# Routed expert FFN, random-feature linear attention, second routed expert FFN

A Trainium2 kernel in raw Bass, and a series of changes to it. Each change is traced through the code, then its result is given.

The kernel normalises 8 batches of 512 rows, routes each row to an expert slot in DRAM, runs the experts, applies linear attention with exponential features batch by batch, and repeats the routed experts. Each engine has its own program, and `steps` can unroll first and last iterations around a `Fori` loop whose body covers two steps. In the attention phase the tensor engine's `attend` works on three batches at once: it projects batch n, finishes batch n - 1, and computes routing logits for batch n - 2. Row buffers such as `x1` alternate by parity, while `a_xn`, `a_rs`, `qk` and the eight PSUM banks are reused every batch. Order between engines comes from semaphores whose thresholds are mostly written as functions of the step number n.

## The inputs

The reference program's inputs, by name, type and shape:

~~~text
L0_attn_x: float32 [8, 512, 256]
L0_attn_Wq: float32 [256, 256]
L0_attn_bq: float32 [256]
L0_attn_Wk: float32 [256, 256]
L0_attn_bk: float32 [256]
L0_attn_Wv: float32 [256, 256]
L0_attn_bv: float32 [256]
L0_attn_Wo: float32 [256, 256]
L0_attn_bo: float32 [256]
L0_attn_R: float32 [16, 16]
L0_ffn_wg: float32 [256, 8]
L0_ffn_w1: float32 [8, 256, 1024]
L0_ffn_b1: float32 [8, 1024]
L0_ffn_w2: float32 [8, 1024, 256]
L0_ffn_b2: float32 [8, 256]
~~~

## The kernel

This version passes the check below. Parts that the changes do not touch are left out, as marked.

~~~python
from contextlib import ExitStack
import concourse.bass as bass
from concourse import mybir
F32 = mybir.dt.float32
BF16 = mybir.dt.bfloat16
F16 = mybir.dt.float16
I32 = mybir.dt.int32
ALU = mybir.AluOpType
ACT = mybir.ActivationFunctionType
AX = mybir.AxisListType
P = 128
HEAD_DIM = 16
EPS_LN = 1e-5
EPS_Z = 1e-8
CAPACITY_FACTOR = 1.25
FAR = 1.0e6
C_GATE, C_ID, C_SHIFT, C_RSTD, EXTRA = 0, 1, 2, 3, 4
W_SCALE, H_SCALE = 64.0, 8.0
def macaron_kernel(nc, x, Wq, bq, Wk, bk, Wv, bv, Wo, bo, R, wg, w1, b1, w2, b2, out):
    NBAT, SEQ, D = x.shape
    E, _, F = w1.shape
    T = NBAT * SEQ
    KD = D // P
    NJ = SEQ // P
    FM = F // P
    CAP = int(CAPACITY_FACTOR * T / E)
    NS = CAP // P
    HALF = CAP // 2
    SLOTS = E * CAP
    ROW = D + EXTRA
    QSCALE = 1.0 / float(HEAD_DIM) ** 0.5
    GT, ID, SHIFT, RSTD = D + C_GATE, D + C_ID, D + C_SHIFT, D + C_RSTD
    x_rows = x.rearrange("b s d -> (b s) d")
    out_rows = out.rearrange("b s d -> (b s) d")
    x1_rows = nc.dram_tensor("x1_rows", [T, D], F32).ap()
    routed = [nc.dram_tensor(f"routed{i}", [SLOTS, ROW], F32).ap() for i in range(2)]
    after_ffn = [x1_rows, out_rows]
    with ExitStack() as ctx:
        def sb(name, shape, dt=F32):
            return ctx.enter_context(nc.sbuf_tensor(name, shape, dt))
        def sem(name):
            return ctx.enter_context(nc.semaphore(name))
        def sem2(name):
            return [sem(f"{name}_even"), sem(f"{name}_odd")]
# ... lines 45 to 101 left out
        def half_precision(words):
            halves = words.bitcast(F16)
            n = halves.shape[-1] // 2
            return [halves[:, i * n:(i + 1) * n] for i in range(2)]
# ... lines 106 to 115 left out
        y_idx = [sb(f"y_idx{i}", [P, NS], I32) for i in range(2)]
        x1 = [sb(f"x1_{i}", [P, NJ, D]) for i in range(2)]
        a_st = sb("a_st", [P, NJ, 6])
        a_mv = sb("a_mv", [P, NJ, 2])
        a_rs = sb("a_rs", [P, NJ, 2])
        a_xn = sb("a_xn", [P, NJ, D])
        a_xT_hi = sb("a_xT_hi", [P, KD, SEQ], F16)
        a_xT_lo = sb("a_xT_lo", [P, KD, SEQ], F16)
        spare = arena
        assert FM * CAP >= (2 * KD + 3 * KD) * SEQ
        def in_spare(block, n):
            return spare[:, block * SEQ:(block + n) * SEQ].rearrange("p (k t) -> p k t", k=n)
# ... lines 128 to 137 left out
        def in_rows(block):
            return spare_rows[:, block * NJ * D:(block + 1) * NJ * D]
# ... lines 140 to 143 left out
        NH = P // HEAD_DIM
# ... lines 145 to 147 left out
        ps = ctx.enter_context(nc.psum_tensor("ps", [P, 8, 512], F32))
        def feat_banks(b):
            return ps[:, b:b + 2, :]
        OUT_BANKS = [(2 + i, 3 * i, min(3, NJ * KD - 3 * i)) for i in range((NJ * KD + 2) // 3)]
        def tok_banks(b):
            return ps[:, b:b + 2, :].rearrange("p b (j d) -> p (b j) d", d=D)
# ... lines 154 to 175 left out
        s_rid = sem("s_rid")
        s_rxn = sem("s_rxn")
        s_rtp = sem("s_rtp")
        s_rxhi = sem("s_rxhi")
# ... lines 180 to 227 left out
        s_ash = sem("s_ash")
        s_axn = sem("s_axn")
        s_xb = sem("s_xb")
        s_atp = sem("s_atp")
        s_axhi = sem("s_axhi")
        s_axlo = sem("s_axlo")
        s_qkps = sem("s_qkps")
        s_qk = sem("s_qk")
        s_qk2 = sem("s_qk2")
        s_vps = sem("s_vps")
        s_v = sem("s_v")
# ... lines 239 to 255 left out
        LOGITS, COUNTS = [3, 6], [2, 7]
        T_BANKS = [6, 7, 0]
        N_CONST = 13
        ALL_ROUTED = 16 * NJ * NBAT // 2
        ALL_SLOTS = 16 * NS * E // 2
        def steps(eng, first, loop_from, loop_to, last, body):
            for n in range(first, loop_from):
                body(n, n // 2, n)
            with eng.Fori(0, (loop_to - loop_from) // 2) as i:
                for u in range(2):
                    body(loop_from + u + 2 * i, (loop_from + u) // 2 + i, loop_from + u)
            for n in range(loop_to, last):
                body(n, n // 2, n)
        def route_rows(r):
            return rows_first[:, r, :, :] if r < NBAT else rows[r % 2]
        def route_xn(r):
            return xn_first[r % 4] if r < NBAT else r_xn[r % 2]
        def route_mv(r):
            return mv_first[:, r, :, :] if r < NBAT else r_mv[r % 2]
        def route_xT(r):
            return xT_first if r < NBAT and r % 2 == 0 else [r_xT_hi[:, :, :], r_xT_lo[:, :, :]]
        def route_bank(r):
            return 0 if r < NBAT and r % 2 == 0 else 4
        def route_idx(r):
            return idx_first[:, r, :] if r < NBAT else r_idx[r % 2]
        QK_ORDER = [1, 2, 0, 3]
        block = ctx.enter_context(nc.Block())
        @block.sync
        def _(sp):
            def load_rows(n):
                sp.dma_start(rows_first[:, n, :, 0:D],
                             x_rows[n * SEQ:(n + 1) * SEQ, :].rearrange("(j p) d -> p j d", p=P)
                             ).then_inc(s_rx[n], 16)
            def fill(ph):
                sp.dma_start(routed[ph].rearrange("(n p) d -> p n d", p=P),
                             filler[:, :, :].to_broadcast([P, SLOTS // P, ROW])).then_inc(s_fill[ph], 16)
            def load_weights(n, h, r):
                e = n - (r // E) * E
                if r >= 2:
                    sp.wait_ge(s_w1lo, KD * (n - 1))
                sp.dma_start(w1_sb[r % 2][:, :, :],
                             w1[bass.ds(e, 1), :, :].rearrange("e (k p) f -> p (e k) f", p=P)
                             ).then_inc(s_w1[r % 2], 16)
                if r >= 2:
                    sp.wait_ge(s_w2lo, 2 * (n - 1))
                sp.dma_start(w2_sb[r % 2][:, :, :],
                             w2[bass.ds(e, 1), :, :].rearrange("e (m p) d -> p (e m) d", p=P)
                             ).then_inc(s_w2[r % 2], 16)
            def load_slots(n, h, r):
                ph = r // E
                if r >= 2:
                    sp.wait_ge(s_yrow, NS * (n - 1))
                    sp.wait_ge(s_yid, n - 1)
                sp.dma_start(xe[r % 2][:, :, :],
                             routed[ph][bass.ds((n - ph * E) * CAP, CAP), :].rearrange("(s p) d -> p s d", p=P)
                             ).then_inc(s_xe[r % 2], 16)
            def load_both(n, h, r):
                load_weights(n, h, r)
                load_slots(n, h, r)
            load_rows(0)
            load_rows(1)
            for i, w in enumerate((Wq, Wk, Wv, Wo)):
                sp.dma_start(w_raw[:, i, :, :], w.rearrange("(m p) d -> p m d", p=P)).then_inc(s_wload, 16)
            sp.dma_start(bias_rows[0:E * FM, :], b1.rearrange("e (m p) -> (e m) p", p=P)).then_inc(s_wload, 16)
            for i, b in enumerate((bq, bk)):
                lo = E * FM + i * KD
                sp.dma_start(bias_rows[lo:lo + KD, :], b.rearrange("(m p) -> m p", p=P)).then_inc(s_wload, 16)
# ... lines 323 to 325 left out
            sp.wait_ge(s_const, N_CONST)
            fill(0)
            load_weights(0, 0, 0)
            load_weights(1, 0, 1)
            sp.dma_start(bv_sb[:, 0, :], bv.rearrange("(a d) -> a d", a=1).to_broadcast([P, D])).then_inc(s_bload, 16)
            sp.dma_start(bo_sb[:, 0, :], bo.rearrange("(a d) -> a d", a=1).to_broadcast([P, D])).then_inc(s_bload, 16)
            sp.dma_start(b2_sb[:, :, :].rearrange("p e d -> p (e d)"),
                         b2.rearrange("(a e) d -> a (e d)", a=1).to_broadcast([P, E * D])).then_inc(s_bload, 16)
            sp.wait_ge(s_rzero, 1)
            for hd in range(P // HEAD_DIM):
                at = slice(hd * HEAD_DIM, (hd + 1) * HEAD_DIM)
                sp.dma_start(r_heads[at, at], R).then_inc(s_rload, 16)
            sp.wait_ge(s_rscat_first, 16 * NJ * NBAT)
            load_slots(0, 0, 0)
            load_slots(1, 0, 1)
            sp.dma_start(x1_rows, x_rows).then_inc(s_base, 16)
            fill(1)
            steps(sp, 2, 2, E, E, load_both)
            def load_x1(n, h, r):
                if r >= 2:
                    sp.wait_ge(s_axn, n - 1)
                    sp.wait_ge(s_xb, n - 1)
                sp.dma_start(x1[r % 2][:, :, :],
                             x1_rows[bass.ds(n * SEQ, SEQ), :].rearrange("(j p) d -> p j d", p=P)
                             ).then_inc(s_ax[r % 2], 16)
            def store_x2(n, h, r):
                sp.wait_ge(s_x2, n + 1)
                sp.dma_start(out_rows[bass.ds(n * SEQ, SEQ), :].rearrange("(j p) d -> p j d", p=P),
                             rows[r % 2][:, :, 0:D]).then_inc(s_keep[r % 2], 16)
            for q in s_yscat:
                sp.wait_ge(q, ALL_SLOTS)
            load_x1(0, 0, 0)
            load_x1(1, 0, 1)
            load_weights(E, E // 2, E)
            load_weights(E + 1, E // 2, E + 1)
            def attention_traffic(n, h, r):
                load_x1(n, h, r)
                store_x2(n - 2, h - 1, r - 2)
            steps(sp, 2, 2, NBAT, NBAT, attention_traffic)
            store_x2(NBAT - 2, NBAT // 2 - 1, NBAT - 2)
            store_x2(NBAT - 1, NBAT // 2 - 1, NBAT - 1)
# ... lines 367 to 376 left out
        def _(pool):
# ... lines 378 to 407 left out
            def route_rstd(n, h, r):
                at = route_mv(r)[:, :, 1:2]
                pool.wait_ge(s_rvar, n + 1)
                pool.tensor_tensor(at, at, eps[:, :, None], ALU.add).then_inc(s_rve, 1)
                pool.wait_ge(s_rve, n + 1)
                pool.tensor_tensor(route_rows(r)[:, :, RSTD:RSTD + 1], at, exponent[:, :, None],
                                   ALU.pow).then_inc(s_rrs, 1)
            def route_scatter(n, h, r):
# ... lines 416 to 434 left out
            def w2_high(n, h, r):
                pool.wait_ge(s_w2[r % 2], 16 * (h + 1))
                if r >= 1:
                    pool.wait_ge(s_y, NS * n)
                pool.sem_inc(s_split_go, 1)
                for i in range(2):
                    nc.gpsimd.tensor_scalar(w2_hi[:, i * FM // 2:(i + 1) * FM // 2, :],
                                            w2_sb[r % 2][:, i * FM // 2:(i + 1) * FM // 2, :],
                                            W_SCALE, None, ALU.mult).then_inc(s_w2hi, 1)
            def slots_out(n, h, r):
                ph = r // E
                pool.wait_ge(s_yid, n + 1)
                for s in range(NS):
                    pool.wait_ge(s_yrow, NS * n + s + 1)
                    pool.sem_inc(s_scatter_go, 1)
                    pool.indirect_dma_start(after_ffn[ph],
                                            bass.IndirectOffsetOnAxis(ap=y_idx[r % 2][:, s:s + 1], axis=0),
                                            y_rows[r % 2][:, s, :], None, bounds_check=T - 1,
                                            oob_is_err=False).then_inc(s_yscat[r % 2], 16)
                if r % E != E - 1:
                    w2_high(n + 1, h if r % 2 == 0 else h + 1, r + 1)
            w2_high(0, 0, 0)
            pool.wait_ge(s_base, 16)
            steps(pool, 0, 0, E - 2, E, slots_out)
            def add_bo(n, h, r):
                pool.wait_ge(s_ax[r % 2], 16 * (h + 1))
                if r >= 2:
                    pool.wait_ge(s_x2, n - 1)
                pool.tensor_tensor(xb[r % 2][:, :, :], x1[r % 2][:, :, :],
                                   bo_sb[:, :, :].to_broadcast([P, NJ, D]), ALU.add).then_inc(s_xb, 1)
            def norm_rstd(n, h, r):
                at = a_mv[:, :, 1:2]
                pool.wait_ge(s_avar, n + 1)
                pool.tensor_tensor(at, at, eps[:, :, None], ALU.add).then_inc(s_ave, 1)
                pool.wait_ge(s_ave, n + 1)
                if r >= 1:
                    pool.wait_ge(s_axn, n)
                pool.tensor_tensor(a_rs[:, :, 1:2], at, exponent[:, :, None], ALU.pow).then_inc(s_ars, 1)
            def attend(n, h, r):
                hb = h - 1 if r % 2 == 0 else h
                if r >= 2:
                    route_scatter(NBAT + n - 2, NBAT // 2 + h - 1, NBAT + r - 2)
                if r < NBAT - 1:
                    norm_rstd(n + 1, h, r + 1)
                if r < NBAT:
                    add_bo(n, h, r)
                if 1 <= r <= NBAT:
                    route_rstd(NBAT + n - 1, NBAT // 2 + hb, NBAT + r - 1)
            pool.wait_ge(s_bload, 48)
            norm_rstd(0, 0, 0)
            steps(pool, 0, 3, NBAT - 1, NBAT + 2, attend)
            w2_high(E, E // 2, E)
            for q in s_keep:
                pool.wait_ge(q, 16 * NBAT // 2)
            steps(pool, E, E, 2 * E - 2, 2 * E, slots_out)
        @block.scalar
        def _(act):
            for i in range(4):
                act.wait_ge(s_wT_pe, i + 1)
                nc.scalar.activation(wT_hi[:, i, :, :].rearrange("p k d -> p (k d)"), ps[:, i, :], ACT.Copy,
                                     scale=W_SCALE).then_inc(s_wT, 1)
            act.wait_ge(s_wT_pe, 5)
            nc.scalar.mul(b1_cols[:, :], ps[:, 4, 0:E * FM], H_SCALE).then_inc(s_wT, 1)
            nc.scalar.mul(qk_bias[:, :], ps[:, 4, E * FM:E * FM + 2 * KD], QSCALE).then_inc(s_wT, 1)
            def route_norm(n, h, r):
                at = route_rows(r)
                act.wait_ge(s_rsh, n + 1)
                if r >= NBAT + 2:
                    act.wait_ge(s_rtp, n - 1)
                elif 4 <= r < NBAT:
                    act.wait_ge(s_rtp, n - 3)
                for j in range(NJ):
                    ins = nc.scalar.activation(route_xn(r)[:, j, :], at[:, j, 0:D], ACT.Identity,
                                               scale=at[:, j, RSTD:RSTD + 1], bias=at[:, j, SHIFT:SHIFT + 1])
                ins.then_inc(s_rxn, 1)
            def route_evacuate(n, h, r):
                act.wait_ge(s_rtp, n + 1)
                if r >= NBAT:
                    act.wait_ge(s_rlg, n)
                elif r >= 2:
                    act.wait_ge(s_rlg, n - 1)
                nc.scalar.copy(route_xT(r)[0], feat_banks(route_bank(r))).then_inc(s_rxhi, 1)
            def route_exp(n, h, r):
                act.wait_ge(s_rdl, n + 1)
                if r >= 1:
                    act.wait_ge(s_rsum, n)
                nc.scalar.activation(r_ex[:, :, :], r_dl[:, :, :], ACT.Exp,
                                     scale=1.0 / W_SCALE).then_inc(s_rex, 1)
            for n in range(4):
                route_norm(n, n // 2, n)
                if n == 1:
                    route_evacuate(0, 0, 0)
            for n in range(NBAT):
                if n + 1 < NBAT:
                    route_evacuate(n + 1, (n + 1) // 2, n + 1)
# ... lines 530 to 532 left out
            def slots_T(n, h, r):
                for c in range((NS + 1) // 2):
                    w = min(2, NS - 2 * c) * P
                    act.wait_ge(s_xtp, 3 * n + c + 1)
                    nc.scalar.copy(xT_hi[:, :, 2 * c * P:2 * c * P + w],
                                   ps[:, T_BANKS[c], :].rearrange("p (k t) -> p k t", k=KD)[:, :, 0:w]
                                   ).then_inc(s_xhi, 1)
            def w1_high(n, h, r):
                act.wait_ge(s_w1[r % 2], 16 * (h + 1))
                if r >= 1:
                    act.wait_ge(s_h, FM * n)
                for k in range(KD):
                    nc.scalar.activation(w1_hi[:, k, :], w1_sb[r % 2][:, k, :], ACT.Copy,
                                         scale=W_SCALE).then_inc(s_w1hi, 1)
            def relu(n, h, r):
                if r >= 1:
                    act.wait_ge(s_y, NS * n)
                for m in range(FM):
                    act.wait_ge(s_h, FM * n + m + 1)
                    if r >= 1 or m >= 2:
                        act.wait_ge(s_hlo, FM * n + m - 1)
                    b = 2 * (m % 2)
                    for dst, done in ((hT_hi[:, m, :], s_hhi), (h_full[:, m % 2, :], s_hf)):
                        nc.scalar.activation(dst.rearrange("p (a t) -> p a t", a=2), ps[:, b:b + 2, 0:HALF],
                                             ACT.Relu, scale=H_SCALE / W_SCALE,
                                             bias=b1_cols[:, bass.ds((n - (r // E) * E) * FM + m, 1)]
                                             ).then_inc(done, 1)
            def expert(n, h, r):
                relu(n, h, r)
                if r % E != E - 1:
                    slots_T(n + 1, h, r + 1)
                    w1_high(n + 1, h if r % 2 == 0 else h + 1, r + 1)
            w1_high(0, 0, 0)
            slots_T(0, 0, 0)
            steps(act, 0, 2, E - 2, E, expert)
            def norm(n, h, r):
                act.wait_ge(s_ash, n + 1)
                if r >= 1:
                    act.wait_ge(s_atp, n)
                for j in range(NJ):
                    ins = nc.scalar.activation(a_xn[:, j, :], x1[r % 2][:, j, :], ACT.Identity,
                                               scale=a_rs[:, j, 1:2], bias=a_rs[:, j, 0:1])
                ins.then_inc(s_axn, 1)
            def attend(n, h, r):
                early, late, placed = r < NBAT, 1 <= r <= NBAT, r >= 2
                if early:
                    act.wait_ge(s_atp, n + 1)
                    if r >= 1:
                        act.wait_ge(s_vps, n)
                    nc.scalar.copy(a_xT_hi[:, :, :], feat_banks(0)).then_inc(s_axhi, 1)
                if placed:
                    route_exp(NBAT + n - 2, h, NBAT + r - 2)
                if late:
                    act.wait_ge(s_otp, n)
                    if r >= 2:
                        act.wait_ge(s_yps, n - 1)
                    nc.scalar.copy(oT_hi, feat_banks(0)).then_inc(s_ohi, 1)
                if early:
                    for i, c in enumerate(QK_ORDER):
                        act.wait_ge(s_qk, 2 * KD * n + i + 1)
                        if i == 0 and r >= 1:
                            act.wait_ge(s_fps, 2 * KD * n)
                        nc.scalar.activation(qk2[:, c, :], qk[:, c, :], ACT.Square).then_inc(s_qk2, 1)
                if r < NBAT - 1:
                    norm(n + 1, h, r + 1)
                if early:
                    for c in range(KD):
                        act.wait_ge(s_fps, 2 * KD * n + c + 1)
                        if c == 0 and r >= 2:
                            act.wait_ge(s_ops, n - 1)
                        nc.scalar.activation(qf[r % 2][:, c, :], ps[:, 4 + c, :], ACT.Exp).then_inc(s_f, 1)
                if late:
                    route_norm(NBAT + n - 1, h, NBAT + r - 1)
                if early:
                    for c in range(KD):
                        act.wait_ge(s_fps, 2 * KD * n + KD + c + 1)
                        if c == 0 and r >= 1:
                            act.wait_ge(s_ktps, n)
                        nc.scalar.activation(kf[:, c, :], ps[:, 4 + KD + c, :], ACT.Exp).then_inc(s_f, 1)
                if late:
                    route_evacuate(NBAT + n - 1, h, NBAT + r - 1)
                if early:
                    act.wait_ge(s_ktps, n + 1)
                    if r >= 2:
                        act.wait_ge(s_kvps, n - 1)
                    nc.scalar.copy(kt[r % 2][:, :, :], tok_banks(6)).then_inc(s_kt, 1)
# ... lines 619 to 624 left out
        def _(pe):
            pe.wait_ge(s_const, N_CONST)
            pe.wait_ge(s_wload, 16 * 7)
            for i in range(4):
                for k in range(KD):
                    for m in range(KD):
                        mm = nc.tensor.transpose(ps[:, i, k * D + m * P:k * D + (m + 1) * P],
                                                 w_raw[:, i, m, k * P:(k + 1) * P], ident[:, :])
                mm.then_inc(s_wT_pe, 1)
            nb = E * FM + 2 * KD
            nc.tensor.transpose(ps[:, 4, 0:nb], bias_rows[:, :], ident[0:nb, 0:nb]).then_inc(s_wT_pe, 1)
            pe.wait_ge(s_wT, 6)
            pe.wait_ge(s_wTlo, 4)
            pe.wait_ge(s_wglo, 1)
            def product(dst, pairs):
                for i, (stationary, moving) in enumerate(pairs):
                    mm = nc.tensor.matmul(dst, stationary, moving, start=(i == 0), stop=(i == len(pairs) - 1))
                return mm
            def rows_T(n, h, r):
                b = route_bank(r)
                pe.wait_ge(s_rxn, n + 1)
                if r > NBAT:
                    pe.wait_ge(s_rxlo, n)
                elif 2 <= r < NBAT:
                    pe.wait_ge(s_rxlo, n - 1)
                for j in range(NJ):
                    for k in range(KD):
                        mm = nc.tensor.transpose(ps[:, b + k, j * P:(j + 1) * P],
                                                 route_xn(r)[:, j, k * P:(k + 1) * P], ident[:, :])
                mm.then_inc(s_rtp, 1)
            def logits(n, h, r):
                pe.wait_ge(s_rxlo, n + 1)
                if r >= 1:
                    pe.wait_ge(s_rdl, n)
                    pe.wait_ge(s_req, n)
                x_hi, x_lo = route_xT(r)
                for j in range(NJ):
                    mm = product(ps[:, LOGITS[r // NBAT], j * E:(j + 1) * E],
                                 [(x[:, k, j * P:(j + 1) * P], w[:, k, :]) for k in range(KD)
                                  for x, w in ((x_hi, wg_hi), (x_hi, wg_lo), (x_lo, wg_hi), (x_lo, wg_lo))])
                mm.then_inc(s_rlg, 1)
            def counts(n, h, r):
                pe.wait_ge(s_roh, n + 1)
                if r % NBAT == 0:
                    pe.wait_ge(s_zero, r // NBAT + 1)
                else:
                    pe.wait_ge(s_rseen, n - r // NBAT)
# ... lines 672 to 690 left out
            def slots_T(n, h, r):
                pe.wait_ge(s_xs, n + 1)
                for c in range((NS + 1) // 2):
                    if c == 2 and r % E:
                        pe.wait_ge(s_hf, FM * n - 1)
                    for s in range(2 * c, min(2 * c + 2, NS)):
                        for k in range(KD):
                            at = k * 2 * P + (s - 2 * c) * P
                            mm = nc.tensor.transpose(ps[:, T_BANKS[c], at:at + P],
                                                     xs[:, s, k * P:(k + 1) * P], ident[:, :])
                    mm.then_inc(s_xtp, 1)
            def hidden(n, h, r):
                pe.wait_ge(s_xlo, 3 * n + 3)
                pe.wait_ge(s_w1lo, KD * (n + 1))
                for m in range(FM):
# ... lines 706 to 709 left out
                    for k in range(KD):
                        for i, (w_part, x_part) in enumerate(parts):
                            for a in range(2):
                                mm = nc.tensor.matmul(ps[:, b + a, 0:HALF], w_part[:, k, m * P:(m + 1) * P],
                                                      x_part[:, k, a * HALF:(a + 1) * HALF],
                                                      start=(k == 0 and i == 0), stop=(k == KD - 1 and i == 2))
                    mm.then_inc(s_h, 1)
            def expert_out(n, h, r):
                pe.wait_ge(s_hhi, FM * (n + 1))
                pe.wait_ge(s_w2lo, 2 * (n + 1))
                for s in range(NS):
# ... lines 721 to 723 left out
                    for w_part in (w2_hi, w2_lo):
                        for m in range(FM):
                            nc.tensor.matmul(ps[:, b, 0:D], hT_hi[:, m, s * P:(s + 1) * P], w_part[:, m, :],
                                             start=(m == 0 and w_part is w2_hi), stop=False)
                    if s == 0:
                        pe.wait_ge(s_hlo, FM * (n + 1))
                    for m in range(FM):
                        mm = nc.tensor.matmul(ps[:, b, 0:D], hT_lo[:, m, s * P:(s + 1) * P], w2_hi[:, m, :],
                                              start=False, stop=(m == FM - 1))
                    mm.then_inc(s_y, 1)
            def expert(n, h, r):
                hidden(n, h, r)
                if r % E != E - 1:
                    slots_T(n + 1, h, r + 1)
                expert_out(n, h, r)
            slots_T(0, 0, 0)
            steps(pe, 0, 2, E - 2, E, expert)
            def attend(n, h, r):
                early, late, placed = r < NBAT, 1 <= r <= NBAT, r >= 2
                b, rb = n - 1, r - 1
                if early:
                    pe.wait_ge(s_axn, n + 1)
                    if r >= 2:
                        pe.wait_ge(s_x2, n - 1)
                    for j in range(NJ):
                        for k in range(KD):
                            mm = nc.tensor.transpose(ps[:, k, j * P:(j + 1) * P],
                                                     a_xn[:, j, k * P:(k + 1) * P], ident[:, :])
                    mm.then_inc(s_atp, 1)
                if late:
                    pe.wait_ge(s_kt, b + 1)
                    pe.wait_ge(s_v, b + 1)
                    for m in range(KD):
                        mm = product(ps[:, 2, m * P:(m + 1) * P],
                                     [(kt[rb % 2][:, j, m * P:(m + 1) * P], vt[rb % 2][:, j, m * P:(m + 1) * P])
                                      for j in range(NJ)])
                    mm.then_inc(s_kvps, 1)
                if placed:
                    logits(NBAT + n - 2, h, NBAT + r - 2)
                if late:
                    pe.wait_ge(s_kv, b + 1)
                    for bank, first, blocks in OUT_BANKS:
                        for g in range(first, first + blocks):
                            j, m = g // KD, g % KD
                            at = (g - first) * (P + NH)
                            mm = nc.tensor.matmul(ps[:, bank, at:at + P + NH],
                                                  qf[rb % 2][:, m, j * P:(j + 1) * P], kv[:, m, :],
                                                  start=True, stop=True)
# ... lines 772 to 774 left out
                if early:
                    pe.wait_ge(s_axlo, n + 1)
                    if r >= 1:
                        pe.wait_ge(s_kt, n)
                    for i, c in enumerate(QK_ORDER):
                        w, m = c // KD, c % KD
                        if c == 0 and late:
                            pe.wait_ge(s_o, b + 1)
                        if c == 2 and placed:
                            pe.wait_ge(s_rdl, NBAT + n - 1)
                            pe.wait_ge(s_req, NBAT + n - 1)
                        if c == 3 and placed:
                            pe.wait_ge(s_rpm, NBAT + n - 1)
                        product(ps[:, 4 + c, :],
# ... lines 789 to 796 left out
                                                     o_tok[:, j * D + k * P:j * D + (k + 1) * P], ident[:, :])
                    mm.then_inc(s_otp, 1)
                if early:
                    for j in range(NJ):
                        mm = product(tok_banks(2)[:, j, :],
                                     [(x_part[:, k, j * P:(j + 1) * P], w_part[:, 2, k, :]) for k in range(KD)
                                      for x_part, w_part in ((a_xT_hi, wT_hi), (a_xT_hi, wT_lo), (a_xT_lo, wT_hi))])
                    mm.then_inc(s_vps, 1)
                if late:
                    pe.wait_ge(s_olo, b + 1)
                    for j in range(NJ):
                        mm = product(tok_banks(0)[:, j, :],
                                     [(o_part[:, m, j * P:(j + 1) * P], w_part[:, 3, m, :]) for m in range(KD)
                                      for o_part, w_part in ((oT_hi, wT_hi), (oT_hi, wT_lo), (oT_lo, wT_hi))])
                    mm.then_inc(s_yps, 1)
                if early:
                    for c in range(2 * KD):
                        if c == 0:
                            pe.wait_ge(s_qk, 2 * KD * (n + 1))
                        nc.tensor.matmul(ps[:, 4 + c, :], r_heads[:, :], qk[:, c, :], start=True, stop=False)
                        pe.wait_ge(s_qk2, 2 * KD * n + QK_ORDER.index(c) + 1)
                        nc.tensor.matmul(ps[:, 4 + c, :], minus_half_head[:, :], qk2[:, c, :],
                                         start=False, stop=True).then_inc(s_fps, 1)
                if late:
                    if early:
                        pe.wait_ge(s_f, 2 * KD * n + KD)
                    rows_T(NBAT + b, h, NBAT + rb)
                if early:
                    pe.wait_ge(s_f, 2 * KD * (n + 1))
                    for j in range(NJ):
                        for m in range(KD):
                            mm = nc.tensor.transpose(tok_banks(6)[:, j, m * P:(m + 1) * P],
                                                     kf[:, m, j * P:(j + 1) * P], ident[:, :])
                    mm.then_inc(s_ktps, 1)
            pe.wait_ge(s_const, N_CONST + 4)
            pe.wait_ge(s_rload, 16 * (P // HEAD_DIM))
            steps(pe, 0, 3, NBAT - 1, NBAT + 2, attend)
            slots_T(E, E // 2, E)
            steps(pe, E, E, 2 * E - 2, 2 * E, expert)
        @block.vector
        def _(dve):
# ... lines 838 to 842 left out
            def route_stats(n, h, r):
# ... lines 844 to 848 left out
                for j in range(NJ):
                    ins = nc.vector.bn_stats(r_st[r % 2][:, j, :], x_at[:, j, 0:D])
                ins.then_inc(s_rst, 1)
                if r >= NBAT:
                    nc.vector.tensor_copy(x_at[:, :, ID:ID + 1],
# ... lines 854 to 858 left out
                for j in range(NJ):
                    ins = nc.vector.bn_aggr(route_mv(r)[:, j, :], r_st[r % 2][:, j, :])
                ins.then_inc(s_rvar, 1)
            def route_low(n, h, r):
                hi, lo = route_xT(r)
                dve.wait_ge(s_rxhi, n + 1)
                nc.vector.tensor_tensor(lo, feat_banks(route_bank(r)), hi, ALU.subtract).then_inc(s_rxlo, 1)
            def route_shift(n, h, r):
                x_at = route_rows(r)
                dve.wait_ge(s_rrs, n + 1)
                nc.vector.scalar_tensor_tensor(out=x_at[:, :, SHIFT:SHIFT + 1], in0=route_mv(r)[:, :, 0:1],
                                               scalar=-1.0, in1=x_at[:, :, RSTD:RSTD + 1],
                                               op0=ALU.mult, op1=ALU.mult).then_inc(s_rsh, 1)
            def route_choose(n, h, r):
# ... lines 873 to 961 left out
            def slots_norm(n, h, r):
                at = xe[r % 2]
                dve.wait_ge(s_xe[r % 2], 16 * (h + 1))
                if r >= 1:
                    dve.wait_ge(s_xtp, 3 * n)
                for s in range(NS):
                    ins = nc.vector.tensor_scalar(xs[:, s, :], at[:, s, 0:D], at[:, s, RSTD:RSTD + 1],
                                                  at[:, s, SHIFT:SHIFT + 1], ALU.mult, ALU.add)
                ins.then_inc(s_xs, 1)
                if r >= 2:
                    dve.wait_ge(s_yscat[r % 2], 16 * NS * h)
                nc.vector.tensor_copy(y_idx[r % 2][:, :, None], at[:, :, ID:ID + 1]).then_inc(s_yid, 1)
            def w1_low(n, h, r):
                for k in range(KD):
                    dve.wait_ge(s_w1hi, KD * n + k + 1)
                    nc.vector.scalar_tensor_tensor(out=w1_lo[:, k, :], in0=w1_sb[r % 2][:, k, :], scalar=W_SCALE,
                                                   in1=w1_hi[:, k, :], op0=ALU.mult,
                                                   op1=ALU.subtract).then_inc(s_w1lo, 1)
            def w2_low(n, h, r, i):
                at = slice(i * FM // 2, (i + 1) * FM // 2)
                dve.wait_ge(s_w2hi, 2 * n + i + 1)
                nc.vector.scalar_tensor_tensor(out=w2_lo[:, at, :], in0=w2_sb[r % 2][:, at, :], scalar=W_SCALE,
                                               in1=w2_hi[:, at, :], op0=ALU.mult,
                                               op1=ALU.subtract).then_inc(s_w2lo, 1)
            def slots_T_low(n, h, r):
                for c in range((NS + 1) // 2):
                    w = min(2, NS - 2 * c) * P
                    dve.wait_ge(s_xhi, 3 * n + c + 1)
                    nc.vector.tensor_tensor(xT_lo[:, :, 2 * c * P:2 * c * P + w],
                                            ps[:, T_BANKS[c], :].rearrange("p (k t) -> p k t", k=KD)[:, :, 0:w],
                                            xT_hi[:, :, 2 * c * P:2 * c * P + w], ALU.subtract).then_inc(s_xlo, 1)
            def h_low(n, h, r, m):
                dve.wait_ge(s_hf, FM * n + m + 1)
                nc.vector.tensor_tensor(hT_lo[:, m, :], h_full[:, m % 2, :], hT_hi[:, m, :],
                                        ALU.subtract).then_inc(s_hlo, 1)
            def slots_add(n, h, r):
                at = xe[r % 2]
                for s in range(NS):
                    q = s % 2 if r % 2 == 0 else (s + 1) % 2
# ... lines 1001 to 1009 left out
                    nc.vector.scalar_tensor_tensor(out=y_rows[r % 2][:, s, :], in0=y_b[:, q, :],
                                                   scalar=at[:, s, GT:GT + 1], in1=at[:, s, 0:D],
                                                   op0=ALU.mult, op1=ALU.add).then_inc(s_yrow, 1)
            def expert(n, h, r):
                hn = h if r % 2 == 0 else h + 1
                for m in range(FM):
                    h_low(n, h, r, m)
                    if m in (FM // 2 - 1, FM // 2 + 1):
                        w2_low(n, h, r, (m - FM // 2 + 1) // 2)
                    if m == FM // 2 and r % E != E - 1:
                        slots_norm(n + 1, hn, r + 1)
                if r % E != E - 1:
                    slots_T_low(n + 1, hn, r + 1)
                    w1_low(n + 1, hn, r + 1)
                slots_add(n, h, r)
            dve.wait_ge(s_bload, 48)
            w1_low(0, 0, 0)
            slots_norm(0, 0, 0)
            slots_T_low(0, 0, 0)
            steps(dve, 0, 2, E - 2, E, expert)
            def norm_stats(n, h, r):
                dve.wait_ge(s_ax[r % 2], 16 * (h + 1))
                for j in range(NJ):
                    ins = nc.vector.bn_stats(a_st[:, j, :], x1[r % 2][:, j, :])
                ins.then_inc(s_ast, 1)
                dve.wait_ge(s_ast, n + 1)
                dve.sem_inc(s_aggr_go, 1)
                for j in range(NJ):
                    ins = nc.vector.bn_aggr(a_mv[:, j, :], a_st[:, j, :])
                ins.then_inc(s_avar, 1)
            def norm_shift(n, h, r):
                dve.wait_ge(s_ars, n + 1)
                if r >= 1:
                    dve.wait_ge(s_axn, n)
                nc.vector.scalar_tensor_tensor(out=a_rs[:, :, 0:1], in0=a_mv[:, :, 0:1], scalar=-1.0,
                                               in1=a_rs[:, :, 1:2], op0=ALU.mult, op1=ALU.mult).then_inc(s_ash, 1)
            def attend(n, h, r):
                early, late, placed = r < NBAT, 1 <= r <= NBAT, r >= 2
                b, rb = n - 1, r - 1
                hb = h - 1 if r % 2 == 0 else h
                hn = h if r % 2 == 0 else h + 1
                if late:
                    dve.wait_ge(s_kvps, b + 1)
                    if rb >= 1:
                        dve.wait_ge(s_ops, b)
                    nc.vector.tensor_tensor(kv[:, :, 0:P], ps[:, 2, 0:D].rearrange("p (m e) -> p m e", e=P),
                                            same_head[:, None, :].to_broadcast([P, KD, P]),
                                            ALU.mult).then_inc(s_kv, 1)
                if early:
                    dve.wait_ge(s_axhi, n + 1)
                    nc.vector.tensor_tensor(a_xT_lo[:, :, :], feat_banks(0), a_xT_hi[:, :, :],
                                            ALU.subtract).then_inc(s_axlo, 1)
                if placed:
                    route_choose(NBAT + n - 2, h, NBAT + r - 2)
                    route_seen(NBAT + n - 2, h, NBAT + r - 2)
                if late:
                    def out_blocks(bank, blocks):
                        return ps[:, bank, 0:blocks * (P + NH)].rearrange("p (g c) -> p g c", c=P + NH)
# ... lines 1068 to 1076 left out
                    for bank, first, blocks in OUT_BANKS:
                        ins = nc.vector.tensor_tensor(
                            o_tok[:, first * P:(first + blocks) * P].rearrange("p (g a e) -> p g a e", g=blocks,
                                                                               e=HEAD_DIM),
                            out_blocks(bank, blocks)[:, :, 0:P].rearrange("p g (a e) -> p g a e", e=HEAD_DIM),
                            zr[:, first:first + blocks, :, None].to_broadcast([P, blocks, NH, HEAD_DIM]), ALU.mult)
                    ins.then_inc(s_o, 1)
                if placed:
                    route_place(NBAT + n - 2, h, NBAT + r - 2)
                if r < NBAT - 1:
                    norm_stats(n + 1, hn, r + 1)
                if early:
                    for i, c in enumerate(QK_ORDER):
                        dve.wait_ge(s_qkps, 2 * KD * n + i + 1)
                        if i == 0 and r >= 1:
                            dve.wait_ge(s_fps, 2 * KD * n)
                        nc.vector.tensor_scalar(qk[:, c, :], ps[:, 4 + c, :], QSCALE / W_SCALE, qk_bias[:, c:c + 1],
                                                ALU.mult, ALU.add).then_inc(s_qk, 1)
                if late:
                    dve.wait_ge(s_ohi, b + 1)
# ... lines 1097 to 1129 left out
_INS = ["L0_attn_x", "L0_attn_Wq", "L0_attn_bq", "L0_attn_Wk", "L0_attn_bk", "L0_attn_Wv", "L0_attn_bv",
        "L0_attn_Wo", "L0_attn_bo", "L0_attn_R", "L0_ffn_wg", "L0_ffn_w1", "L0_ffn_b1", "L0_ffn_w2", "L0_ffn_b2"]
_OUTS = [((8, 512, 256), "float32")]
def kernel(**inputs):
# ... lines 1134 to 1139 left out
    for name in _INS:
        a = _np.ascontiguousarray(inputs[name])
        arrays[f"in_{name}_dram"] = a
        args.append(nc.dram_tensor(f"in_{name}_dram", a.shape, _mybir.dt.from_np(a.dtype), kind="ExternalInput").ap())
    for i, (shape, dtype) in enumerate(_OUTS):
        dt = _mybir.dt.from_np(_np.dtype(dtype))
        args.append(nc.dram_tensor(f"out_{i}_dram", shape, dt, kind="ExternalOutput").ap())
# ... lines 1147 to 1151 left out
~~~

## The check

Each version is built for the chip and then run in the instruction-level simulator with its race detector on. The run must end, and the outputs must be finite and agree with the reference within bounds. A version can fail by a data race (a PSUM bank conflict among them), a semaphore race, a deadlock, NaN or inf, wrong values, a read of memory that it has not written, or a refusal by the build. The simulator fills memory that was never written with NaN and refuses most reads of bytes that still belong to an earlier tile.

## Change 1, to the kernel above

~~~diff
--- before.py
+++ after.py
@@ -343,7 +343,7 @@
             steps(sp, 2, 2, E, E, load_both)
             def load_x1(n, h, r):
                 if r >= 2:
-                    sp.wait_ge(s_axn, n - 1)
+                    sp.wait_ge(s_axn, NJ * (n - 1))
                     sp.wait_ge(s_xb, n - 1)
                 sp.dma_start(x1[r % 2][:, :, :],
                              x1_rows[bass.ds(n * SEQ, SEQ), :].rearrange("(j p) d -> p j d", p=P)
@@ -468,7 +468,7 @@
                 pool.tensor_tensor(at, at, eps[:, :, None], ALU.add).then_inc(s_ave, 1)
                 pool.wait_ge(s_ave, n + 1)
                 if r >= 1:
-                    pool.wait_ge(s_axn, n)
+                    pool.wait_ge(s_axn, NJ * n)
                 pool.tensor_tensor(a_rs[:, :, 1:2], at, exponent[:, :, None], ALU.pow).then_inc(s_ars, 1)
             def attend(n, h, r):
                 hb = h - 1 if r % 2 == 0 else h
@@ -504,9 +504,9 @@
                 elif 4 <= r < NBAT:
                     act.wait_ge(s_rtp, n - 3)
                 for j in range(NJ):
-                    ins = nc.scalar.activation(route_xn(r)[:, j, :], at[:, j, 0:D], ACT.Identity,
-                                               scale=at[:, j, RSTD:RSTD + 1], bias=at[:, j, SHIFT:SHIFT + 1])
-                ins.then_inc(s_rxn, 1)
+                    nc.scalar.activation(route_xn(r)[:, j, :], at[:, j, 0:D], ACT.Identity,
+                                               scale=at[:, j, RSTD:RSTD + 1], bias=at[:, j, SHIFT:SHIFT + 1]
+                                               ).then_inc(s_rxn, 1)
             def route_evacuate(n, h, r):
                 act.wait_ge(s_rtp, n + 1)
                 if r >= NBAT:
@@ -570,9 +570,8 @@
                 if r >= 1:
                     act.wait_ge(s_atp, n)
                 for j in range(NJ):
-                    ins = nc.scalar.activation(a_xn[:, j, :], x1[r % 2][:, j, :], ACT.Identity,
-                                               scale=a_rs[:, j, 1:2], bias=a_rs[:, j, 0:1])
-                ins.then_inc(s_axn, 1)
+                    nc.scalar.activation(a_xn[:, j, :], x1[r % 2][:, j, :], ACT.Identity,
+                                         scale=a_rs[:, j, 1:2], bias=a_rs[:, j, 0:1]).then_inc(s_axn, 1)
             def attend(n, h, r):
                 early, late, placed = r < NBAT, 1 <= r <= NBAT, r >= 2
                 if early:
@@ -642,12 +641,12 @@
                 return mm
             def rows_T(n, h, r):
                 b = route_bank(r)
-                pe.wait_ge(s_rxn, n + 1)
                 if r > NBAT:
                     pe.wait_ge(s_rxlo, n)
                 elif 2 <= r < NBAT:
                     pe.wait_ge(s_rxlo, n - 1)
                 for j in range(NJ):
+                    pe.wait_ge(s_rxn, NJ * n + j + 1)
                     for k in range(KD):
                         mm = nc.tensor.transpose(ps[:, b + k, j * P:(j + 1) * P],
                                                  route_xn(r)[:, j, k * P:(k + 1) * P], ident[:, :])
@@ -746,6 +745,7 @@
                     if r >= 2:
                         pe.wait_ge(s_x2, n - 1)
                     for j in range(NJ):
+                        pe.wait_ge(s_axn, NJ * n + j + 1)
                         for k in range(KD):
                             mm = nc.tensor.transpose(ps[:, k, j * P:(j + 1) * P],
                                                      a_xn[:, j, k * P:(k + 1) * P], ident[:, :])
@@ -1040,7 +1040,7 @@
             def norm_shift(n, h, r):
                 dve.wait_ge(s_ars, n + 1)
                 if r >= 1:
-                    dve.wait_ge(s_axn, n)
+                    dve.wait_ge(s_axn, NJ * n)
                 nc.vector.scalar_tensor_tensor(out=a_rs[:, :, 0:1], in0=a_mv[:, :, 0:1], scalar=-1.0,
                                                in1=a_rs[:, :, 1:2], op0=ALU.mult, op1=ALU.mult).then_inc(s_ash, 1)
             def attend(n, h, r):
~~~

The change makes `route_norm` and `norm` increment `s_rxn` and `s_axn` once per row block, places a wait for each block inside the transposes' `j` loops, and multiplies three other `s_axn` thresholds by `NJ`. Two things are to be checked: whether every wait on `s_rxn` and `s_axn` uses a threshold that matches the new counts, and whether each transpose reads its block of `route_xn(r)` or `a_xn` only after that block is written.

With SEQ = 512, `NJ` is 4. Each activation of `route_norm` and `norm` now carries its own increment, so step n moves `s_rxn`, and batch n moves `s_axn`, from 4n to 4n + 4. `load_x1` reuses batch n - 2's slot and asks `NJ * (n - 1)`, the total of batches 0 to n - 2. `norm_rstd` and `norm_shift` ask `NJ * n`, the total of all batches that read the old `a_rs`. The remaining `pe.wait_ge(s_axn, n + 1)` never asks more than 4n + 1, so it holds nothing back. These thresholds fit the new counts.

Block j's transposes stand behind a wait for `NJ * n + j + 1`. The Trainium skill's PSUM page states that ScalarE's queue is strict FIFO and that an engine instruction's increment fires on its completion, so this count means blocks 0 to j are written.

Of the counts that transposes raise, `norm` waits for `s_atp` at n, and `route_norm` for `s_rtp` at n - 1 or lower, so neither needs a transpose of its own step. Every transpose reads a finished block.

Verdict: it passes the check.

Result: the version passed the check.

## Change 2, on top of change 1

~~~diff
--- before.py
+++ after.py
@@ -641,6 +641,7 @@
                 return mm
             def rows_T(n, h, r):
                 b = route_bank(r)
+                pe.wait_ge(s_rxn, n + 1)
                 if r > NBAT:
                     pe.wait_ge(s_rxlo, n)
                 elif 2 <= r < NBAT:
@@ -741,7 +742,6 @@
                 early, late, placed = r < NBAT, 1 <= r <= NBAT, r >= 2
                 b, rb = n - 1, r - 1
                 if early:
-                    pe.wait_ge(s_axn, n + 1)
                     if r >= 2:
                         pe.wait_ge(s_x2, n - 1)
                     for j in range(NJ):
~~~

The change adds a wait for `s_rxn` at `n + 1` at the top of `rows_T` and removes the wait for `s_axn` at `n + 1` ahead of the transposes in the tensor engine's `attend`. Two things are to be checked: whether the added `s_rxn` wait can always be satisfied where `rows_T` reaches it, and whether the remaining `s_axn` wait covers every block of `a_xn` that is transposed.

After the added wait, `rows_T` passes at most one `s_rxlo` wait and meets `pe.wait_ge(s_rxn, NJ * n + j + 1)` with j = 0, which asks 4n + 1. For n = 0 both lines ask 1; for n = 15 they ask 16 and 61. Between the two lines the tensor engine issues no transpose and no increment, so stopping at the first withholds nothing that stopping at the second would have given. `route_norm` of step n needs `s_rsh` and transposes of earlier steps only, so its four increments do not depend on this call. The added wait is met whenever the stronger one is.

`norm` increments `s_axn` once per block, taking it from 4n to 4n + 4. The remaining `pe.wait_ge(s_axn, NJ * n + j + 1)` is inside `for j` and ahead of `for k`, so both transposes of block j stand behind it. Batch 0 asks 1, 2, 3, 4, and batch 7 asks 29 to 32, the final total. The removed line asked only n + 1, and no `a_xn` block was read between it and the loop. All four blocks are covered.

Verdict: it passes the check.

Result: the version passed the check.

## Change 3, on top of change 1

~~~diff
--- before.py
+++ after.py
@@ -741,7 +741,6 @@
                 early, late, placed = r < NBAT, 1 <= r <= NBAT, r >= 2
                 b, rb = n - 1, r - 1
                 if early:
-                    pe.wait_ge(s_axn, n + 1)
                     if r >= 2:
                         pe.wait_ge(s_x2, n - 1)
                     for j in range(NJ):
~~~

The change removes the wait for `s_axn` at `n + 1` ahead of the `j` loop in the tensor engine's `attend`, leaving the wait for `NJ * n + j + 1` inside it. Two things are to be checked: whether the wait inside the loop orders each transpose after the activation that writes its `a_xn` block, and whether the earlier accesses to the PSUM banks those transposes write have finished.

`norm` raises `s_axn` after each of its four blocks. Inside the loop, `pe.wait_ge(s_axn, NJ * n + j + 1)` precedes the `KD` = 2 transposes of block j: batch 0 asks 1 to 4, batch 7 asks 29 to 32. Activations finish in queue order, so the count 4n + j + 1 is reached only when block j is written. The removed line asked n + 1, never more than the 4n + 1 asked at j = 0. Every transpose follows its activation.

The transposes write banks 0 and 1. For n = 0 the removed wait and the first wait in the loop both ask 1, and no tensor instruction writes PSUM between their places, so whatever the old wait ordered is still ordered.

For n = 1, the preceding `attend` passed `pe.wait_ge(s_axlo, n + 1)`, behind both the scalar and the vector reads of `feat_banks(0)`. From n = 2 the preceding `attend` also passed the `s_olo` wait, and `pe.wait_ge(s_x2, n - 1)` remains ahead of the loop. The banks are free at the first write.

Verdict: it passes the check.

Result: the version passed the check.

## Change 4, to the kernel above

~~~diff
--- before.py
+++ after.py
@@ -746,6 +746,7 @@
                     if r >= 2:
                         pe.wait_ge(s_x2, n - 1)
                     for j in range(NJ):
+                        pe.wait_ge(s_axn, NJ * n + j + 1)
                         for k in range(KD):
                             mm = nc.tensor.transpose(ps[:, k, j * P:(j + 1) * P],
                                                      a_xn[:, j, k * P:(k + 1) * P], ident[:, :])
~~~

The change adds a wait for `s_axn` at `NJ * n + j + 1` before each row block's transposes in the tensor engine's `attend`, leaving the increments in `norm` as they are. Two things are to be checked: whether `s_axn` reaches each threshold the new wait asks for, and whether `norm`, which waits for `s_atp` before the next batch, can proceed while the tensor engine waits.

`norm` ends with `ins.then_inc(s_axn, 1)` outside its `j` loop, one increment per batch. The new wait asks `NJ * n + j + 1` with `NJ` = 4. For batch 0 that is 1, 2, 3 and 4, while `norm` of batch 0 supplies exactly 1. Block 0 is transposed and the tensor engine then stops at j = 1, asking 2. Over all eight batches the semaphore gets to 8, where the last threshold asked is 32.

The second increment belongs to `norm` of batch 1, called in the scalar engine's `attend` for n = 0. That body begins with `act.wait_ge(s_atp, n + 1)`, asking 1, and `norm` of batch 1 itself waits for `s_atp` at 1. `s_atp` is incremented by `mm.then_inc(s_atp, 1)`, on the last transpose of block 3.

The circle is closed. The tensor engine, at `s_axn` = 1, needs 2 to start block 1; the scalar engine, at `s_atp` = 0, needs 1 before it can give that second increment; and `s_atp` cannot rise until blocks 1 to 3 are transposed. Neither queue moves again.

Verdict: it deadlocks.

Result: the version deadlocked.

~~~text
DeadlockException: Deadlock detected!
simulate(): machine quiescent with 51 timeline(s) still parked — deadlock:
  core 0 I-1552: parked on SemWait { wait: SyncWait { sync_type: semaphore, id: 192, ant_name: Some("s_atp"), wait_mode: sem_ge_imm, wait_value: Some(1), wait_reg: None }, receive_overhead_ns: 8 }
  core 0 I-1554: parked on DeviceAcquire { device: Engine { engine: Activation, component: WAIT_STAGE }, role: OTHER, parts: DeviceParts { mask: 65535, mode: 0 } }
  core 0 I-1556: parked on DeviceAcquire { device: Engine { engine: Activation, component: WAIT_STAGE }, role: OTHER, parts: DeviceParts { mask: 65535, mode: 0 } }
  core 0 I-1558: parked on DeviceAcquire { device: Engine { engine: Activation, component: WAIT_STAGE }, role: OTHER, parts: DeviceParts { mask: 65535, mode: 0 } }
[cut]
~~~

## Change 5, on top of change 3

~~~diff
--- before.py
+++ after.py
@@ -1039,7 +1039,7 @@
             def norm_shift(n, h, r):
                 dve.wait_ge(s_ars, n + 1)
                 if r >= 1:
-                    dve.wait_ge(s_axn, NJ * n)
+                    dve.wait_ge(s_axn, n)
                 nc.vector.scalar_tensor_tensor(out=a_rs[:, :, 0:1], in0=a_mv[:, :, 0:1], scalar=-1.0,
                                                in1=a_rs[:, :, 1:2], op0=ALU.mult, op1=ALU.mult).then_inc(s_ash, 1)
             def attend(n, h, r):
~~~

The change lowers the `s_axn` threshold in `norm_shift` from `NJ * n` to `n`, while `norm` still increments `s_axn` once per row block. Two things are to be checked: whether all `NJ` activations of the previous batch have read `a_rs[:, :, 0:1]` before `norm_shift` overwrites it, and whether reaching `s_ars` at `n + 1` implies that `s_axn` has reached `NJ * n`.

`norm` uses `a_rs[:, j, 0:1]` as bias in four activations, and `norm_shift` rewrites that column for the next batch. The earlier readers are finished when `s_axn` is 4n. The lowered wait asks n: for n = 1 it asks 1, which is block 0 of batch 0, with three readers still open. By itself that line does not protect the column, so the order has to come from another wait, such as the one above it, `dve.wait_ge(s_ars, n + 1)`.

`s_ars` is incremented once per `norm_rstd`, by the `ALU.pow` instruction. Pool calls `norm_rstd` in batch order, so n + 1 requires the call for batch n to have completed. For n of 1 or more, that call executes `pool.wait_ge(s_axn, NJ * n)` directly ahead of the `ALU.pow` instruction, so the increment exists only once `s_axn` has reached 4n. For n = 1 Pool needs 4 before `s_ars` becomes 2; for n = 7 it needs 28 before `s_ars` becomes 8.

Reaching `s_ars` at n + 1 therefore implies all four reads of every earlier batch. The vector engine overwrites a column that no activation still reads.

Verdict: it passes the check.

Result: the version passed the check.

## Change 6, to the kernel above

~~~diff
--- before.py
+++ after.py
@@ -642,7 +642,6 @@
                 return mm
             def rows_T(n, h, r):
                 b = route_bank(r)
-                pe.wait_ge(s_rxn, n + 1)
                 if r > NBAT:
                     pe.wait_ge(s_rxlo, n)
                 elif 2 <= r < NBAT:
~~~

The change removes the wait for `s_rxn` at `n + 1` from the top of `rows_T`, leaving its conditional waits on `s_rxlo`. Two things are to be checked: whether the transposes of `route_xn(r)` are ordered after the activations of `route_norm` that write it, and whether the `s_rtp` increment still tells `route_evacuate` that the banks hold the transposed rows of step `n`.

For r = 0 neither branch in `rows_T` applies: `r > NBAT` is false, and so is `2 <= r < NBAT`. The tensor engine then reaches the transposes of step 0 having waited, in the printed lines, only for `s_const`, `s_wload`, `s_wT` at 6, `s_wTlo` and `s_wglo`. `s_wT` at 6 covers the scalar engine's four weight copies and two bias scalings. The activations of `route_norm` come after those in the scalar engine's program, behind `s_rsh`, and their increment of `s_rxn` no longer has a waiter here.

The transpose of `route_xn(r)[:, 0, 0:P]` therefore reads a block that `route_norm` writes with no semaphore between the two: a data race at block 0 of step 0. In `rows_T` itself step 1 has no `s_rxlo` wait either, and step 2's asks 1, which implies `route_evacuate` of step 0, an instruction ahead of `route_norm` of step 2 in the scalar engine's program. On a chip the transpose could take bytes from before the normalisation.

`mm.then_inc(s_rtp, 1)` still fires on the last transpose, so `route_evacuate` starts after all eight. It then copies banks whose contents, at step 0, no semaphore ties to the normalised rows.

Verdict: it fails with a data race.

Result: the version failed with a data race.

~~~text
RaceCondition: Single-core race (core 0)
READ(arena) without proper synchronization with prior op WRITE(arena) which is Activation instruction #7, but this READ is only synchronized with Activation instructions through #6.
Prior Instruction I-1055 : ACT Activation wait:S[s_rsh]>=1 out=[dt.float32@arena_set+1024:[[5120, 128], [1, 256]]] in=[dt.float32@rows_first_set:[[8320, 128], [1, 256]], dt.float32@rows_first_set+258:[[8320, 128], [1, 1]], dt.float32@rows_first_set+259:[[8320, 128], [1, 1]], 0] func=ActivationFunctionType.Identity 
Current Instruction I-2237 :  PE Matmult wait:S[s_wglo]>=1 out=[dt.float32@ps_set:[[4096, 128], [1, 128]]] in=[dt.float32@ident_set:[[128, 128], [1, 128]], dt.float32@arena_set+1024:[[5120, 128], [1, 128]]] start_tensor_calc=True stop_tensor_calc=True is_transpose=True tile_size=(128, 128) tile_position=(0, 0) 
~~~
